# A change to a kernel

A Trainium2 kernel in Tile for eight cores. Each change is traced through the code before it is run; then its result is given, and at the end why.

## The inputs

From the reference program:

~~~python
kernel_name = 'mk_seq_preln_d1_jaxref_r8_9670b2'
~~~

The reference program's inputs, by name, type and shape, before any split over the cores:

~~~text
L0_attn_x: bfloat16 [16, 256, 128]
L0_attn_Wq: bfloat16 [128, 128]
L0_attn_Wk: bfloat16 [128, 128]
L0_attn_Wv: bfloat16 [128, 128]
L0_attn_Wo: bfloat16 [128, 128]
L0_ffn_Wqkv: bfloat16 [6, 128, 3072]
L0_ffn_q_scale: bfloat16 [6, 64]
L0_ffn_k_scale: bfloat16 [6, 64]
L0_ffn_Wo: bfloat16 [6, 1024, 128]
L0_ffn_ln_g: bfloat16 [6, 128]
L0_ffn_ln_b: bfloat16 [6, 128]
L0_ffn_W1: bfloat16 [6, 128, 682]
L0_ffn_b1: bfloat16 [6, 682]
L0_ffn_W2: bfloat16 [6, 341, 128]
L0_ffn_b2: bfloat16 [6, 128]
~~~

## The kernel

This version passes the check below.

~~~python
import contextlib
import math
import ml_dtypes
import numpy as np
from concourse import bass, mybir
from concourse.alu_op_type import AluOpType as Alu
F32 = mybir.dt.float32
BF = mybir.dt.bfloat16
Act = mybir.ActivationFunctionType
AX = mybir.AxisListType
DEPTH = 6
NEG = -1.0e30
def input_shard_spec():
    return {"L0_attn_x": (("core_a", "core_b", "hbm"), None, None)}
def _consts():
    cols = {}
    parts = []
    def add(name, arr):
        a = np.zeros((128, arr.shape[1]), np.float32)
        a[: arr.shape[0]] = arr
        o = sum(p.shape[1] for p in parts)
        cols[name] = (o, arr.shape[1])
        parts.append(a)
    add("ident", np.eye(128))
    add("ones", np.full((128, 128), 1.0 / 128))
    add("center", np.eye(128) - 1.0 / 128)
    p = np.arange(128)
    add("tri", np.where(p[None, :] > p[:, None], NEG, 0))
    E4 = np.zeros((128, 2, 32))
    for which in range(2):
        for half in range(2):
            E4[half * 64:(half + 1) * 64, which, 2 * half + which] = 1
    add("E", E4.reshape(128, 64))
    pm = np.zeros((128, 128))
    pm[p, p ^ 32] = 1
    add("perm", pm)
    m = np.zeros((128, 2, 4, 2, 32), np.float32)
    a = p % 32
    b = np.arange(32)
    m[:, :, :, 0, :] = np.where(b[None, :] < a[:, None], NEG, 0)[:, None, None]
    m[:, :, :, 1, :] = np.where(b[None, :] > a[:, None], NEG, 0)[:, None, None]
    m[:32, 0, :, 0, :] = NEG
    add("lmask", m.reshape(128, 512))
    return np.concatenate(parts, 1).astype(ml_dtypes.bfloat16), cols
def _rope():
    half = np.arange(0, 64, 2, dtype=np.float64)
    inv = 1.0 / 10000.0 ** (half / 64)
    t = np.arange(256, dtype=np.float64)
    fr = t[:, None] * inv[None, :]
    base = (half + 0.4 * 64) / (1.4 * 64)
    power = (t - 128) / 16
    sc = base[None, :] ** power[:, None]
    cos, sin = np.cos(fr), np.sin(fr)
    out = np.zeros((128, 4, 256), np.float32)
    for which in range(2):
        s = sc if which == 0 else 1.0 / sc
        C = np.concatenate([cos * s, cos * s], 1).T
        S = np.concatenate([sin * s, -sin * s], 1).T
        out[:64, 2 * which] = C
        out[64:, 2 * which] = C
        out[:64, 2 * which + 1] = S
        out[64:, 2 * which + 1] = S
    kb = np.full((128, 1), 0.5 * math.log(LNS), np.float32)
    for c in range(4):
        kb[[32 * c, 32 * c + 2]] += math.log(8.0)
    cap = np.full((128, 1), 1e12, np.float32)
    for c in range(4):
        cap[[32 * c, 32 * c + 2]] *= 8.0
    tiny = np.full((128, 1), LNS * 1e-33, np.float32)
    return np.concatenate([out.reshape(128, 1024), kb, cap, tiny], 1).astype(np.float32)
def kernel(tc, ins, outs):
    with contextlib.ExitStack() as es:
        _Kernel(tc, ins, outs, es).run()
CH = [(0, 128), (128, 256), (341, 469), (469, 597), (256, 341), (597, 682)]
LNS = 65536.0
class _Kernel:
    def __init__(self, tc, ins, outs, es):
        self.tc, self.nc, self.ins, self.out = tc, tc.nc, ins, outs[0]
        self.cst = es.enter_context(tc.sbuf_pool(name="cst", bufs=1))
        self.wp = es.enter_context(tc.sbuf_pool(name="wp", bufs=2))
        self.dr = es.enter_context(tc.tile_pool(name="dr", bufs=2, space=bass.MemoryType.DRAM))
        self.ps = es.enter_context(tc.psum_pool(name="ps", bufs=3))
        self.wk = es.enter_context(tc.sbuf_pool(name="wk", bufs=2))
        self.W = {}
        self.cur = 0
        self.last_tab = None
        self.at = [(-1, 0), (-1, 0)]
        self.ready = 0
    def bank(self, tag, name, dt=F32):
        bufs = BANKS[tag]
        return self.ps.tile([128, 512 if dt == F32 else 1024], dt, name="%s_%d" % (name, self.cur), tag="ps_" + tag, bufs=bufs)
    def tab_op(self, ins):
        if self.last_tab is not None:
            self.tc.add_manual_dep(ins.ins, self.last_tab.ins.name, mybir.DependencyInfo(
                mybir.DependencyClass.NoSync, mybir.DependencyReason.DATA), reason="table order")
        self.last_tab = ins
        return ins
    def act(self, *a, **k):
        return self.tab_op(self.nc.scalar.activation(*a, **k))
    def C(self, name, rows=128):
        o, n = self.cc[name]
        return self.cb[:rows, o:o + n]
    def eng(self, e):
        return {"v": self.nc.vector, "p": self.nc.gpsimd, "s": self.nc.scalar}[e]
    def copy(self, e, dst, src):
        if e == "s":
            self.nc.scalar.copy(dst, src)
        else:
            self.eng(e).tensor_copy(dst, src)
    def queue(self, e):
        return {"y": self.nc.sync, "p": self.nc.gpsimd, "s": self.nc.scalar}[e]
    def pc(self, i, l):
        return self.pcol[:, i, l:l + 1]
    def setup(self):
        nc, ins, cst = self.nc, self.ins, self.cst
        cb_np, self.cc = _consts()
        cdram = nc.inline_tensor(cb_np, name="cbf")
        rdram = nc.inline_tensor(_rope(), name="rope")
        self.tab_op(nc.scalar.preload_act_table_set("natural_log_exp_and_others"))
        self.xrow = cst.tile([128, 2, 2, 128], BF, name="xrow")
        self.cb = cst.tile([128, cb_np.shape[1]], BF, name="cb")
        self.w0 = cst.tile([128, 4, 128], BF, name="w0")
        nc.sync.dma_start(self.xrow[:, 0], ins["L0_attn_x"][0, :, :].rearrange("(p i) d -> p i d", i=2))
        nc.scalar.dma_start(self.cb[:, 0:512], cdram[:, 0:512])
        for i, n in enumerate(["Wq", "Wk", "Wv", "Wo"]):
            (nc.sync if i % 2 else nc.scalar).dma_start(self.w0[:, i, :], ins["L0_attn_" + n][:, :])
        nc.sync.dma_start(self.xrow[:, 1], ins["L0_attn_x"][1, :, :].rearrange("(p i) d -> p i d", i=2))
        nc.sync.dma_start(self.cb[:, 512:], cdram[:, 512:])
        prow = cst.tile([6, 64 + 64 + 128 + 128 + 682 + 128], BF, name="prow")
        off = 0
        poff = {}
        for key, src, n in (("qs", "L0_ffn_q_scale", 64), ("ks", "L0_ffn_k_scale", 64), ("g", "L0_ffn_ln_g", 128),
                            ("b", "L0_ffn_ln_b", 128), ("b1", "L0_ffn_b1", 682), ("b2", "L0_ffn_b2", 128)):
            poff[key] = off
            nc.gpsimd.dma_start(prow[:, off:off + n], ins[src][:, :])
            off += n
        self.prow, self.poff = prow, poff
        rope = cst.tile([128, 1027], F32, name="rope")
        self.rope = rope[:, 0:1024].rearrange("p (a b c) -> p a b c", a=2, b=2)
        self.kb = rope[:, 1024:1027]
        self.load_layer(0)
        nc.sync.dma_start(rope[:], rdram[:, :])
        self.load_layer(1)
        self.epsb = cst.tile([128, 1], F32, name="epsb")
        nc.vector.memset(self.epsb[:], 1e-5)
        self.xs = {}
        for b in range(2):
            for k in range(2):
                t = cst.tile([128, 256], BF, name="xs%d%d" % (b, k))
                nc.vector.memset(t[64:128, 0:1], 0.0)
                self.xs[b, k] = t
        self.x1 = [cst.tile([128, 256], F32, name="x1_%d" % b) for b in range(2)]
        self.sres = [cst.tile([128, 256], F32, name="sres%d" % b) for b in range(2)]
        self.mine = [cst.tile([128, 256], BF, name="mine%d" % b) for b in range(2)]
        self.w0T = cst.tile([128, 4, 128], BF, name="w0T")
        self.w0p = cst.tile([128, 2, 16, 32], BF, name="w0p")
        nc.vector.memset(self.w0p[:], 0.0)
    def params(self):
        nc = self.nc
        pst = self.bank("s", "pst")
        self.pcol = self.cst.tile([128, 11, 6], F32, name="pcol")
        self.lnb = self.cst.tile([128, 6], BF, name="lnb")
        specs = [(i, h, k, 0, 64) for i, k in enumerate(("qs", "ks")) for h in (0, 64)]
        specs += [(2, 0, "g", 0, 128), (3, 0, "b", 0, 128), (4, 0, "b2", 0, 128)]
        specs += [(5 + i, 0, "b1", a, b) for i, (a, b) in enumerate(CH)]
        for i, o, k, a, b in specs:
            nc.tensor.matmul(pst[o:o + b - a, i * 6:i * 6 + 6], self.prow[:, self.poff[k] + a:self.poff[k] + b],
                             self.ident[:6, :6], start=True, stop=True)
        nc.vector.tensor_copy(self.pcol[:, 0:9, :], pst[:, 0:54].rearrange("p (a b) -> p a b", b=6))
        nc.vector.tensor_copy(self.pcol[:85, 9:11, :], pst[:85, 54:66].rearrange("p (a b) -> p a b", b=6))
        nc.vector.tensor_copy(self.lnb[:], self.pcol[:, 3, :])
    def load_layer(self, l):
        if l >= DEPTH:
            return
        nc, wp, ins = self.nc, self.wp, self.ins
        q = self.queue(PLACE["wq"] if l > 1 else "y")
        w = {}
        w["qkv"] = wp.tile([128, 3072], BF, name="qkv")
        q.dma_start(w["qkv"][:], ins["L0_ffn_Wqkv"][l, :, :])
        w["o"] = wp.tile([128, 8, 128], BF, name="wo")
        src = ins["L0_ffn_Wo"][l, :, :].rearrange("(g j d) n -> j d g n", g=4, j=4)
        for j in range(4):
            half, k = j // 2, j % 2
            q.dma_start(w["o"][half * 64:half * 64 + 64, k * 4:k * 4 + 4, :], src[j])
        w["1"] = wp.tile([128, 682], BF, name="w1")
        q.dma_start(w["1"][:], ins["L0_ffn_W1"][l, :, :])
        w["2"] = wp.tile([128, 3, 128], BF, name="w2")
        q.dma_start(w["2"][:, 0:2, :], ins["L0_ffn_W2"][l, 0:256, :].rearrange("(c p) n -> p c n", p=128))
        q.dma_start(w["2"][:85, 2, :], ins["L0_ffn_W2"][l, 256:341, :])
        self.W[l] = w
    def prep_layer(self, l, eng):
        if l >= DEPTH:
            return
        self.ready = l + 1
        nc, wp, w = self.nc, self.wp, self.W[l]
        w["tab"] = wp.tile([128, 2, 2, 256], BF, name="tab", bufs=2)
        for i in (1, 0):
            eng.tensor_scalar(w["tab"][:, i], self.rope[:, i], self.pc(i, l), None, Alu.mult)
        w["1g"] = wp.tile([128, 682], BF, name="w1g", bufs=2)
        eng.tensor_scalar(w["1g"][:], w["1"][:], self.pc(2, l), None, Alu.mult)
        pb = self.bank("s", "pb")
        for i, (a, b) in enumerate(CH):
            nc.tensor.matmul(pb[:b - a, i:i + 1], w["1"][:, a:b], self.lnb[:, l:l + 1], start=True, stop=True)
        w["bias"] = wp.tile([128, 6], F32, name="bias")
        nc.vector.tensor_tensor(w["bias"][:, 0:4], pb[:, 0:4], self.pcol[:, 5:9, l], Alu.add)
        nc.vector.tensor_tensor(w["bias"][:85, 4:6], pb[:85, 4:6], self.pcol[:85, 9:11, l], Alu.add)
    def ahead(self):
        n = len(self.W)
        if n < DEPTH and min(self.at) >= (n - 2, len(STEPS) - 1) and self.at[0] >= (n - 1, AHEAD[0]):
            self.load_layer(n)
        n = self.ready
        if 2 <= n < len(self.W) and self.at[0] >= (n - 1, AHEAD[1]):
            self.prep_layer(n, self.eng(PLACE["prep"][2]))
    def layernorm(self, b, src_b, src_sub, out_dt):
        nc, wk = self.nc, self.wk
        pm = self.bank(TAG["pm"], "pm")
        if out_dt == BF:
            nc.tensor.matmul(pm[:, 0:256], self.center, src_b, start=True, stop=True)
            xc = pm[:, 0:256]
        else:
            nc.tensor.matmul(pm[:, 0:256], self.ones, src_b, start=True, stop=True)
            xc = wk.tile([128, 256], out_dt, name="xc%d" % b, bufs=1)
            nc.vector.tensor_tensor(xc[:], src_sub, pm[:, 0:256], Alu.subtract)
        sq = wk.tile([128, 256], BF, name="lnsq%d" % b)
        if out_dt == BF or PLACE["lnsq"][0] == "s":
            nc.scalar.activation(sq[:], xc[:], Act.Square)
        else:
            nc.vector.tensor_tensor(sq[:], xc[:], xc[:], Alu.mult)
        nc.tensor.matmul(pm[:, 256:512], self.ones, sq[:], start=True, stop=True)
        ve = wk.tile([128, 256], F32, name="ve%d" % b, bufs=1)
        self.act(ve[:], pm[:, 256:512], Act.Ln, bias=self.epsb[:])
        rs = wk.tile([128, 256], out_dt, name="rs%s%d" % ("f" if out_dt == F32 else "b", b), bufs=1)
        self.act(rs[:], ve[:], Act.Exp, scale=-0.5)
        return xc, rs
    def shift(self, b, k):
        nc, xs, s = self.nc, self.xs[b, k], self.sres[b]
        self.copy(PLACE["shift"][2 * k], xs[0:64, :], s[0:64, :])
        self.copy(PLACE["shift"][2 * k + 1], xs[64:128, 1:256], s[64:128, 0:255])
        return xs
    def w0_prep(self):
        nc = self.nc
        pw = self.bank("s", "pw", BF)
        for i in range(4):
            nc.tensor.transpose(pw[:, i * 128:(i + 1) * 128], self.w0[:, i, :], self.ident)
        nc.vector.tensor_copy(self.w0T[:], pw[:, 0:512].rearrange("p (a b) -> p a b", a=4))
        nc.vector.tensor_copy(self.w0p[:, :, :, 0:8], self.w0T[:, 0:2, :].rearrange("p a (h d) -> p a h d", d=8))
    def first(self, b):
        nc, wk, ident = self.nc, self.wk, self.ident
        pxt = self.bank("s", "pxt", BF)
        for i in range(2):
            nc.tensor.transpose(pxt[:, i * 128:(i + 1) * 128], self.xrow[:, b, i, :], ident)
        x0 = wk.tile([128, 256], F32, name="x0_%d" % b, bufs=1)
        xb0 = wk.tile([128, 256], BF, name="xb0_%d" % b, bufs=1)
        pv_ = pxt[:, 0:256].rearrange("p (i q) -> p q i", i=2)
        nc.vector.tensor_copy(xb0[:].rearrange("p (q i) -> p q i", i=2), pv_)
        nc.scalar.copy(x0[:].rearrange("p (q i) -> p q i", i=2), pv_)
        yield 1.0
        xc, rs = self.layernorm(b, xb0[:], x0[:], BF)
        xn = wk.tile([128, 256], BF, name="xn0_%d" % b, bufs=1)
        nc.vector.tensor_tensor(xn[:], xc[:], rs[:], Alu.mult)
        yield 1.5
        if b == 0:
            self.w0_prep()
        qkT = wk.tile([128, 2, 4, 256], BF, name="qkT%d" % b, bufs=1, tag="kt%d" % b)
        for g2 in range(2):
            for which in range(2):
                pq = self.bank(TAG["pq"], "pq")
                for k in range(2):
                    g = g2 * 2 + k
                    nc.tensor.matmul(pq[:, k * 256:(k + 1) * 256],
                                     self.w0p[:, which, 4 * g:4 * g + 4, :].rearrange("p a b -> p (a b)"), xn[:],
                                     start=True, stop=True)
                dst = qkT[:, which, 2 * g2:2 * g2 + 2, :].rearrange("p a b -> p (a b)")
                f = 1.0 if which else 1.0 / math.sqrt(8.0)
                if PLACE["qk0"][2 * g2 + which] == "s":
                    nc.scalar.activation(dst, pq[:], Act.Copy, scale=f)
                else:
                    nc.vector.tensor_scalar(dst, pq[:], f, None, Alu.mult)
            yield L0["proj"]
        v9 = wk.tile([128, 2, 16, 9], BF, name="v9_%d" % b, bufs=1)
        nc.gpsimd.memset(v9[:], 1.0)
        pvv = self.bank(TAG["pvv"], "pvv")
        for t in range(2):
            nc.tensor.matmul(pvv[:, t * 128:(t + 1) * 128], xn[:, t * 128:(t + 1) * 128], self.w0T[:, 2, :],
                             start=True, stop=True)
        nc.vector.tensor_copy(v9[:, :, :, 0:8], pvv[:, 0:256].rearrange("p (t h d) -> p t h d", t=2, d=8))
        yield 0.5
        po = self.bank("o", "po0")
        nmx = wk.tile([128, 16, 3], F32, name="nmx%d" % b, bufs=1)
        nm1 = wk.tile([128, 16], F32, name="nm1_%d" % b, bufs=1)
        S, P = {}, {}
        def scores(h):
            s = S[h] = self.bank(TAG["s0"][h % 4], "s0")
            g, j = h // 4, h % 4
            r = slice(32 * j, 32 * j + 8)
            tri2 = self.C("tri").unsqueeze(1).to_broadcast([128, 2, 128])
            nc.tensor.matmul(s[:, 0:512].rearrange("p (a b) -> p a b", b=256)[:, :, 0:128], self.ident, tri2, start=True,
                             stop=False, skip_group_check=True)
            nc.tensor.matmul(s[:, 0:128], qkT[r, 0, g, 0:128], qkT[r, 1, g, 0:128], start=False, stop=False,
                             skip_group_check=True)
            nc.tensor.matmul(s[:, 128:384], qkT[r, 0, g, 128:256], qkT[r, 1, g, 0:256], start=False, stop=True,
                             skip_group_check=True)
            nc.vector.tensor_reduce(nmx[:, h, :], s[:, 0:384].rearrange("p (a b) -> p a b", a=3), AX.X, Alu.max,
                                    negate=True)
            self.eng(PLACE["nm1"][h]).tensor_tensor(nm1[:, h:h + 1], nmx[:, h, 1:2], nmx[:, h, 2:3], Alu.min)
        def soft(h):
            if h % 2 == 0:
                P[h // 2] = wk.tile([128, 1024], BF, name="P0_%d" % b, tag="P%d" % b)[:, 0:768].rearrange("p (a b) -> p a b", a=2)
            p = P[h // 2]
            s = S.pop(h)
            self.act(p[:, h % 2, 0:128], s[:, 0:128], Act.Exp, bias=nmx[:, h, 0:1])
            self.act(p[:, h % 2, 128:384], s[:, 128:384], Act.Exp, bias=nm1[:, h:h + 1])
        def pv(hp):
            p = P.pop(hp)
            ptp = self.bank("s", "ptp", BF)
            for i in range(6):
                nc.tensor.transpose(ptp[:, i * 128:(i + 1) * 128], p[:, i // 3, (i % 3) * 128:(i % 3 + 1) * 128],
                                    ident)
            pt = wk.tile([128, 1280], BF, name="pt0_%d" % b, tag="PT%d" % b)[:, 0:768].rearrange("p (a b) -> p a b", a=2)
            dst = pt.rearrange("p a b -> p (a b)")
            self.copy(PLACE["pt0"][hp], dst, ptp[:, 0:768])
            for k in range(2):
                h = 2 * hp + k
                o0 = po[:, h * 9:h * 9 + 9]
                o1 = po[:, 144 + h * 9:144 + h * 9 + 9]
                nc.tensor.matmul(o0, pt[:, k, 0:128], v9[:, 0, h, :], start=True, stop=True)
                nc.tensor.matmul(o1, pt[:, k, 128:256], v9[:, 0, h, :], start=True, stop=False)
                nc.tensor.matmul(o1, pt[:, k, 256:384], v9[:, 1, h, :], start=False, stop=True)
        d1, d2 = L0["lag"]
        for h in range(16 + d2):
            if h < 16:
                scores(h)
            if d1 <= h < 16 + d1:
                soft(h - d1)
            if h >= d2 and (h - d2) % 2 == 0 and h - d2 < 16:
                pv((h - d2) // 2)
            yield L0["head"]
        aT = wk.tile([128, 256], BF, name="aT%d" % b, bufs=1)
        pat = self.bank("s", "pat", BF)
        rd = wk.tile([128, 2, 16], F32, name="rd0_%d" % b, bufs=1)
        pov = po[:, 0:288].rearrange("p (t h d) -> p t h d", t=2, d=9)
        nc.vector.reciprocal(rd[:], pov[:, :, :, 8])
        ar = wk.tile([128, 2, 16, 8], BF, name="ar0_%d" % b, bufs=1)
        for t in range(2):
            nc.vector.tensor_tensor(ar[:, t], pov[:, t, :, 0:8], rd[:, t].unsqueeze(2).to_broadcast([128, 16, 8]),
                                    Alu.mult)
            nc.tensor.transpose(pat[:, t * 128:(t + 1) * 128], ar[:, t].rearrange("p h d -> p (h d)"), ident)
        nc.vector.tensor_copy(aT[:], pat[:, 0:256])
        yield 1.0
        py0 = self.bank("s", "py0")
        nc.tensor.matmul(py0[:, 0:256], self.w0T[:, 3, :], aT[:], start=True, stop=True)
        x1 = self.x1[b]
        nc.vector.tensor_tensor(x1[:], x0[:], py0[:, 0:256], Alu.add)
        nc.vector.tensor_copy(xb0[:], x1[:])
        yield 1.0
        xc, rs = self.layernorm(b, xb0[:], x1[:], F32)
        nc.vector.tensor_tensor(self.sres[b][:], xc[:], rs[:], Alu.mult)
        yield 1.0
    def layer(self, b, l):
        nc, wk, ident, w = self.nc, self.wk, self.ident, self.W[l]
        qkv, tab = w["qkv"], w["tab"]
        xs = self.shift(b, 0)
        yield 0.5
        kt = wk.tile([128, 8, 256], BF, name="kt%d" % b, bufs=1, tag="kt%d" % b)
        qt = wk.tile([128, 8, 256], BF, name="qt%d" % b, bufs=1)
        raws, sqs, rbs = {}, {}, {}
        def raw(which, c2):
            gp = c2 // 2
            if gp not in sqs:
                sqs[gp] = wk.tile([128, 2, 4, 256], BF, name="sq%d" % b, bufs=1)
            p = self.bank(TAG["pA"], "pA")
            for k in range(2):
                base = 1024 * which + (2 * c2 + k) * 128
                nc.tensor.matmul(p[:, k * 256:(k + 1) * 256], qkv[:, base:base + 128], xs[:], start=True, stop=True)
            a = raws[which, c2] = wk.tile([128, 2, 256], BF, name="a%d" % b, bufs=8)
            self.copy(PLACE["a"][2 * c2 + which], a[:].rearrange("p a b -> p (a b)"), p[:])
            sq = sqs[gp][:, which, 2 * (c2 % 2):2 * (c2 % 2) + 2, :]
            e = PLACE["sq"][2 * c2 + which]
            if e == "s":
                nc.scalar.activation(sq.rearrange("p a b -> p (a b)"), p[:], Act.Square)
            else:
                self.eng(e).tensor_tensor(sq, a[:], a[:], Alu.mult)
        def rr(gp):
            sq = sqs.pop(gp)
            pss = self.bank(TAG["pss"], "pss")
            for which in range(2):
                for c4 in range(4):
                    nc.tensor.matmul(pss[32 * c4:32 * c4 + 32, 0:256], self.C("E")[:, which * 32:which * 32 + 32],
                                     sq[:, which, c4, :], start=(which == 0), stop=(which == 1), skip_group_check=True)
            ln = wk.tile([128, 256], F32, name="lnss%d" % b)
            self.act(ln[:], pss[:, 0:256], Act.Ln, scale=LNS, bias=self.kb[:, 2:3])
            r = wk.tile([128, 256], BF, name="r%d" % b)
            self.act(r[:], ln[:], Act.Exp, scale=-0.5, bias=self.kb[:, 0:1])
            nc.vector.tensor_scalar(r[:], r[:], self.kb[:, 1:2], None, Alu.min)
            rd = self.dr.tile([128, 256], BF, name="rd%d" % b)
            self.queue(PLACE["rq"][0]).dma_start(rd[:], r[:])
            rb = rbs[gp] = wk.tile([128, 4, 2, 256], BF, name="rb%d" % b, bufs=2)
            rv = rd[:].rearrange("(c x w) t -> x c (w t)", x=16, w=2)
            for hh in range(2):
                self.queue(PLACE["rq"][1 + hh]).dma_start(rb[64 * hh:64 * hh + 64].rearrange("p c w t -> p c (w t)"),
                                  rv[hh].unsqueeze(0).to_broadcast([64, 4, 512]))
        def rot(which, c2):
            a = raws.pop((which, c2))
            o = 2 * (c2 % 2)
            rb = rbs[c2 // 2][:, o:o + 2, which, :]
            mode = PLACE["rot"][2 * c2 + which]
            if mode != "o":
                ar = wk.tile([128, 2, 256], BF, name="ar%d" % b, bufs=2)
                self.eng(mode).tensor_tensor(ar[:], a[:], rb, Alu.mult)
                a = ar
            u = wk.tile([128, 2, 2, 256], BF, name="u%d" % b, bufs=3)
            self.eng(PLACE["u"][2 * c2 + which]).tensor_tensor(u[:], a[:].unsqueeze(1).to_broadcast([128, 2, 2, 256]),
                                    tab[:, which].unsqueeze(2).to_broadcast([128, 2, 2, 256]), Alu.mult)
            p = self.bank(TAG["pR"], "pR")
            nc.tensor.matmul(p[:], ident, u[:, 0].rearrange("p a b -> p (a b)"), start=True, stop=False)
            nc.tensor.matmul(p[:], self.C("perm"), u[:, 1].rearrange("p a b -> p (a b)"), start=False, stop=True)
            dst = (qt if which == 0 else kt)[:, 2 * c2:2 * c2 + 2, :]
            if mode != "o":
                nc.scalar.copy(dst.rearrange("p a b -> p (a b)"), p[:])
            else:
                nc.vector.tensor_tensor(dst, rb, p[:].rearrange("p (a b) -> p a b", a=2), Alu.mult)
        v4 = wk.tile([128, 8, 256], BF, name="v4_%d" % b, bufs=1)
        wv = qkv[:, 2048:3072].rearrange("p (g j d) -> p j g d", g=4, j=4)
        def values(w2):
            pv = self.bank(TAG["pv4"], "pv4")
            for wi in range(2):
                for j in range(4):
                    wd = 2 * w2 + wi
                    nc.tensor.matmul(pv[32 * j:32 * j + 32, wi * 256:wi * 256 + 256],
                                     xs[:, 32 * wd:32 * wd + 32], wv[:, j], start=True, stop=True)
            self.copy(PLACE["v4"][w2], v4[:, 2 * w2:2 * w2 + 2, :].rearrange("p a b -> p (a b)"), pv[:])
        Ps, Pns, PTs, Ss = {}, {}, {}, {}
        def s1(gp, half):
            pS = self.bank("s", "pS")
            nc.tensor.matmul(pS[:], ident, self.C("lmask"), start=True, stop=False, skip_group_check=True)
            hp = slice(64 * half, 64 * half + 64)
            for wd in range(8):
                t, gq = wd // 4, wd % 4
                for c4 in range(4):
                    c = 4 * gp + c4
                    col = (t * 4 + c4) * 64
                    o = slice(32 * gq, 32 * gq + 32)
                    lo = 32 if wd == 0 else 0
                    nc.tensor.matmul(pS[o, col + lo:col + 64], qt[hp, c, 32 * wd:32 * wd + 32],
                                     kt[hp, c, 32 * wd - 32 + lo:32 * wd + 32], start=False, stop=False,
                                     skip_group_check=True)
            nm = wk.tile([128, 8], BF, name="nm%d" % b)
            nc.vector.tensor_reduce(nm[:], pS[:].rearrange("p (a b) -> p a b", b=64), AX.X, Alu.max, negate=True)
            Ss[gp, half] = pS, nm
        def s2(gp, half):
            pS, nm = Ss.pop((gp, half))
            if half == 0:
                Ps[gp] = wk.tile([128, 1024], BF, name="P%d" % b, tag="P%d" % b)[:].rearrange("p (x a h b) -> p x a h b", x=2, a=8, h=2)
            P = Ps[gp]
            nc.tensor.matmul(pS[:], ident, nm[:].unsqueeze(2).to_broadcast([128, 8, 64]), start=False, stop=True,
                             skip_group_check=True)
            self.act(P[:, :, :, half, :].rearrange("p x a b -> p a x b"),
                     pS[:].rearrange("p (a x b) -> p a x b", a=8, x=2), Act.Exp)
        def norm(gp, half):
            eng = self.eng(PLACE["pn"][2 * gp + half])
            P = Ps[gp]
            if half == 0:
                Pns[gp] = wk.tile([128, 2, 8, 2, 32], BF, name="Pn%d" % b)
            den = wk.tile([128, 8], F32, name="den%d" % b)
            if PLACE["den"][2 * gp + half] == "v":
                nc.vector.tensor_reduce(den[:], P[:, :, :, half, :].rearrange("p x a b -> p a x b"), AX.XY, Alu.add)
            else:
                pp = wk.tile([128, 8, 32], F32, name="pp%d" % b)
                nc.gpsimd.tensor_tensor(pp[:], P[:, 0, :, half, :], P[:, 1, :, half, :], Alu.add)
                nc.vector.tensor_reduce(den[:], pp[:], AX.X, Alu.add)
            rden = wk.tile([128, 8], F32, name="rden%d" % b)
            nc.vector.reciprocal(rden[:], den[:])
            eng.tensor_tensor(Pns[gp][:, :, :, half, :].rearrange("p x a b -> p a x b"),
                              P[:, :, :, half, :].rearrange("p x a b -> p a x b"),
                              rden[:].unsqueeze(2).unsqueeze(3).to_broadcast([128, 8, 2, 32]), Alu.mult)
        def trans(gp):
            Pn = Pns.pop(gp)
            pT = self.bank("s", "pT", BF)
            PT = wk.tile([128, 1280], BF, name="PT%d" % b, tag="PT%d" % b)
            for x_ in range(2):
                for t in range(2):
                    for gh in range(2):
                        a = (t * 2 + gh) * 2
                        o = gh * 512 + (1 - x_) * 256 + t * 128
                        nc.tensor.transpose(pT[:, o:o + 128], Pn[:, x_, a:a + 2, :, :].rearrange("p a h b -> p (a h b)"),
                                            ident)
            for k in range(2):
                self.copy(PLACE["pt"][2 * gp + k], PT[:, 512 * k:512 * k + 512], pT[:, 512 * k:512 * k + 512]) if PLACE["pt"][2 * gp] != PLACE["pt"][2 * gp + 1] else None
            if PLACE["pt"][2 * gp] == PLACE["pt"][2 * gp + 1]:
                self.copy(PLACE["pt"][2 * gp], PT[:, 0:1024], pT[:])
            PTs[gp] = PT
        OT = wk.tile([128, 2, 4, 256], BF, name="OT%d" % b, bufs=1)
        def pvs(gp):
            PT = PTs.pop(gp)
            pO = [self.bank("o", "pO%d" % k) for k in range(2)]
            for gh in range(2):
                g = 2 * gp + gh
                for wd in range(8):
                    for j in range(4):
                        r = slice(32 * j, 32 * j + 32)
                        st = v4[r, wd, g * 64:g * 64 + 64]
                        po = pO[j % 2][64 * (j // 2):64 * (j // 2) + 64, gh * 256:(gh + 1) * 256]
                        base = gh * 512 + 32 * wd
                        if wd == 7:
                            mv = PT[r, base:base + 32]
                            o_ = po[:, 32 * wd:32 * wd + 32]
                        else:
                            mv = PT[r, base:base + 576].rearrange("p (a k) -> p a k", k=288)[:, :, 0:32]
                            o_ = po[:, 32 * wd:32 * wd + 64].rearrange("p (a k) -> p a k", a=2)
                        nc.tensor.matmul(o_, st, mv, start=(wd == 0 and gh == 0), stop=(wd == 7),
                                         skip_group_check=True)
            for k in range(2):
                self.copy(PLACE["ot"][2 * gp + k], OT[:, k, 2 * gp:2 * gp + 2, :].rearrange("p a b -> p (a b)"), pO[k][:])
        sres = self.sres[b]
        def proj():
            py = self.bank(TAG["py"], "py")
            for i in range(4):
                nc.tensor.matmul(py[:, 0:256], w["o"][:, (i // 2) * 4 + i % 2, :], OT[:, i // 2, i % 2, :], start=(i == 0), stop=False)
            for i in range(4):
                nc.tensor.matmul(py[:, 0:256], w["o"][:, (i // 2) * 4 + 2 + i % 2, :], OT[:, i // 2, 2 + i % 2, :], start=False, stop=(i == 3))
            nc.vector.tensor_tensor(sres[:], sres[:], py[:, 0:256], Alu.add)
        box = {}
        def ln():
            x2 = self.shift(b, 1)
            xc, rs = self.layernorm(b, x2[:], x2[:], BF)
            xn = wk.tile([128, 256], BF, name="xn%d" % b, bufs=1)
            nc.vector.tensor_tensor(xn[:], xc[:], rs[:], Alu.mult)
            box["xn"] = xn
        def ffn1():
            xn = box["xn"]
            hid = wk.tile([128, 3, 256], BF, name="hid%d" % b, bufs=1)
            pags, ges = [], []
            for i, (ia, ig) in enumerate(((0, 2), (1, 3), (4, 5))):
                (a0, a1), (g0, g1) = CH[ia], CH[ig]
                n = a1 - a0
                pag = self.bank(TAG["pag"], "pag")
                nc.tensor.matmul(pag[:n, 256:512], w["1g"][:, g0:g1], xn[:], start=True, stop=True)
                nc.tensor.matmul(pag[:n, 0:256], w["1g"][:, a0:a1], xn[:], start=True, stop=True)
                ge = wk.tile([128, 256], BF, name="ge%d" % b, bufs=3)
                self.act(ge[:n], pag[:n, 256:512], Act.Gelu, bias=w["bias"][:n, ig:ig + 1])
                nc.vector.scalar_tensor_tensor(hid[:n, i, :], pag[:n, 0:256], w["bias"][:n, ia:ia + 1], ge[:n], Alu.add,
                                               Alu.mult)
            self.tab_op(nc.scalar.preload_act_table_set("natural_log_exp_and_others"))
            box["hid"] = hid
        def ffn2():
            hid = box["hid"]
            pf = self.bank(TAG["pf"], "pf")
            for i, n in enumerate((128, 128, 85)):
                nc.tensor.matmul(pf[:, 0:256], w["2"][:n, i, :], hid[:n, i, :], start=(i == 0), stop=(i == 2))
            nc.vector.scalar_tensor_tensor(sres[:], pf[:, 0:256], self.pc(4, l), sres[:], Alu.add, Alu.add)
        do = {"raw": raw, "rr": rr, "val": values, "rot": rot, "s1": s1, "s2": s2, "norm": norm, "trans": trans, "pvs": pvs,
              "proj": proj, "ln": ln, "ffn1": ffn1, "ffn2": ffn2}
        for i, (name, *args, cost) in enumerate(STEPS):
            do[name](*args)
            self.at[b] = (l, i)
            self.ahead()
            yield cost
    def last(self, b):
        nc, wk = self.nc, self.wk
        fin = wk.tile([128, 2, 128], BF, name="fin%d" % b, bufs=1)
        tv = lambda t: t[:].rearrange("p (q i) -> p i q", i=2)
        nc.vector.tensor_tensor(fin[:], tv(self.x1[b]), tv(self.sres[b]), Alu.add)
        pfin = self.bank("s", "pfin", BF)
        for i in range(2):
            nc.tensor.transpose(pfin[:, i * 128:(i + 1) * 128], fin[:, i, :], self.ident)
        nc.vector.tensor_copy(self.mine[b][:], pfin[:, 0:256])
        self.gather(b)
        yield 1.0
    def stream(self, b):
        yield from self.first(b)
        for l in range(DEPTH):
            yield from self.layer(b, l)
        yield from self.last(b)
    def run(self):
        nc, tc = self.nc, self.tc
        self.setup()
        self.ident, self.ones, self.center = self.C("ident"), self.C("ones"), self.C("center")
        def extra(g):
            first = True
            n = 0
            for c in g:
                yield c
                n += 1
                if n == L0["prep"][0]:
                    self.params()
                if n == L0["prep"][1]:
                    self.prep_layer(0, self.eng(PLACE["prep"][0]))
                if n == L0["prep"][2]:
                    self.prep_layer(1, self.eng(PLACE["prep"][1]))
        streams = [extra(self.stream(0)), self.stream(1)]
        t = [0.0, OFFSET]
        while streams[0] is not None or streams[1] is not None:
            b = min((i for i in range(2) if streams[i] is not None), key=lambda i: t[i])
            try:
                self.cur = b
                t[b] += next(streams[b])
            except StopIteration:
                streams[b] = None
    def gather(self, b):
        nc, tc = self.nc, self.tc
        every = self.cst.tile([128, 8, 256], BF, name="every%d" % b)
        with tc.collective(replica_groups=[list(range(8))], shared_outs=[every[:]], sems=1) as col:
            (recv,) = col.sems
            col.remote_dma_broadcast_einops(every[:], self.mine[b][:], remote_sem=recv, repeat="R p f -> S p R f")
            col.wait_inc(recv, 16, acquire=[every[:]])
        nc.sync.dma_start(self.out[:, :, :].rearrange("(r s) (p i) d -> s p r (i d)", s=2, i=2)[b], every[:])
OFFSET = 8.0
L0 = {"proj": 1.0, "head": 1.0, "lag": (2, 4), "prep": (14, 14, 14)}
AHEAD = [12, 20]
TAG = {"pm": "u", "pq": "u", "pvv": "u", "pA": "u", "pss": "u", "pR": "u", "pv4": "u", "py": "u", "pag": "u", "pf": "u",
       "s0": "uuuu"}
BANKS = {"u": 3, "s": 2, "o": 2, "w": 1}
PLACE = {"shift": "vvvv", "a": "ssssssss", "sq": "svsvsvsv", "u": "vvvvvvpp", "v4": "ssss", "pt": "vvvv", "ot": "ssss",
         "rq": "yyy", "wq": "y", "pn": "pppv",
         "rot": "oooooooo", "qk0": "svsv", "nm1": "v" * 16, "pt0": "vvsvvsvv", "prep": "vpp", "lnsq": "ss", "den": "vvvv"}
STEPS = [
    ("raw", 1, 0, 1.2), ("raw", 0, 0, 1.2), ("raw", 1, 1, 1.2), ("raw", 0, 1, 1.2), ("rr", 0, 0.0),
    ("raw", 1, 2, 1.2), ("raw", 0, 2, 1.2), ("raw", 1, 3, 1.2), ("raw", 0, 3, 1.2), ("rr", 1, 0.0),
    ("val", 0, 0.8), ("val", 1, 0.8), ("rot", 1, 0, 1.2), ("rot", 0, 0, 1.2), ("rot", 1, 1, 1.2), ("rot", 0, 1, 1.2),
    ("s1", 0, 0, 0.0), ("rot", 1, 2, 1.2), ("s1", 0, 1, 0.0), ("s2", 0, 0, 0.0), ("rot", 0, 2, 1.2), ("s2", 0, 1, 0.0),
    ("norm", 0, 0, 0.0), ("rot", 1, 3, 1.2), ("norm", 0, 1, 0.0), ("rot", 0, 3, 1.2), ("trans", 0, 0.8),
    ("s1", 1, 0, 0.0), ("s1", 1, 1, 0.0), ("val", 2, 1.0), ("s2", 1, 0, 0.0), ("val", 3, 1.0), ("s2", 1, 1, 0.0),
    ("norm", 1, 0, 1.0), ("pvs", 0, 1.0), ("norm", 1, 1, 1.0), ("trans", 1, 1.0), ("pvs", 1, 1.0),
    ("proj", 1.0), ("ln", 1.0), ("ffn1", 1.5), ("ffn2", 1.0),
]
~~~

## The check

Each version is built for the chip and then run in the instruction-level simulator with its race detector on. The run must end, and the outputs must be finite and agree with the reference within bounds. A version can fail by a data race, a semaphore race, a deadlock, NaN or inf, wrong values, a read of memory that it has not written, or a refusal by the build. The simulator fills memory that was never written with NaN and refuses most reads of bytes that still belong to an earlier tile. Tile gives a tile its slot at its first write; tiles of one tag take their slots in the order in which the code first writes them, while other ready work may be reordered; a deadlock over slots is found when the kernel is built. The race detector takes semaphore waits and drains, with what follows from them, as order. Queue order serves between TensorE's matmuls and transposes, except in the row-tile case below; on another engine it does not order a compute instruction's write after an earlier compute instruction's read, whatever the distance. It also counts as data races, when nothing orders them, two engines on one PSUM bank and 32-partition quadrant, reads included; two matmuls from different row tiles of one tiling mode into one bank and quadrant; and two Pool instructions in which different Q7 cores both read or both write the same 16 partitions, the cores being counted from each operand's start partition. A wait on an engine's compute instruction covers its earlier compute instructions. Most reads of SBUF or PSUM bytes last written under another tensor's name are refused, padding included.

## Change 1, to the kernel above

~~~diff
--- before.py
+++ after.py
@@ -289,20 +289,23 @@
         nmx = wk.tile([128, 16, 3], F32, name="nmx%d" % b, bufs=1)
         nm1 = wk.tile([128, 16], F32, name="nm1_%d" % b, bufs=1)
         S, P = {}, {}
-        def scores(h):
-            s = S[h] = self.bank(TAG["s0"][h % 4], "s0")
-            g, j = h // 4, h % 4
-            r = slice(32 * j, 32 * j + 8)
+        def scores(h0):
             tri2 = self.C("tri").unsqueeze(1).to_broadcast([128, 2, 128])
-            nc.tensor.matmul(s[:, 0:512].rearrange("p (a b) -> p a b", b=256)[:, :, 0:128], self.ident, tri2, start=True,
-                             stop=False, skip_group_check=True)
-            nc.tensor.matmul(s[:, 0:128], qkT[r, 0, g, 0:128], qkT[r, 1, g, 0:128], start=False, stop=False,
-                             skip_group_check=True)
-            nc.tensor.matmul(s[:, 128:384], qkT[r, 0, g, 128:256], qkT[r, 1, g, 0:256], start=False, stop=True,
-                             skip_group_check=True)
-            nc.vector.tensor_reduce(nmx[:, h, :], s[:, 0:384].rearrange("p (a b) -> p a b", a=3), AX.X, Alu.max,
-                                    negate=True)
-            self.eng(PLACE["nm1"][h]).tensor_tensor(nm1[:, h:h + 1], nmx[:, h, 1:2], nmx[:, h, 2:3], Alu.min)
+            hs = (h0, h0 + 1)
+            for h in hs:
+                s = S[h] = self.bank(TAG["s0"][h % 4], "s0")
+                nc.tensor.matmul(s[:, 0:512].rearrange("p (a b) -> p a b", b=256)[:, :, 0:128], self.ident, tri2, start=True,
+                                 stop=False, skip_group_check=True)
+            for lo, hi, q in ((0, 128, 0), (128, 384, 128)):
+                for h in hs:
+                    g, j = h // 4, h % 4
+                    r = slice(32 * j, 32 * j + 8)
+                    nc.tensor.matmul(S[h][:, lo:hi], qkT[r, 0, g, q:q + 128], qkT[r, 1, g, 0:hi - lo], start=False,
+                                     stop=(lo > 0), skip_group_check=True)
+            for h in hs:
+                nc.vector.tensor_reduce(nmx[:, h, :], S[h][:, 0:384].rearrange("p (a b) -> p a b", a=3), AX.X, Alu.max,
+                                        negate=True)
+                self.eng(PLACE["nm1"][h]).tensor_tensor(nm1[:, h:h + 1], nmx[:, h, 1:2], nmx[:, h, 2:3], Alu.min)
         def soft(h):
             if h % 2 == 0:
                 P[h // 2] = wk.tile([128, 1024], BF, name="P0_%d" % b, tag="P%d" % b)[:, 0:768].rearrange("p (a b) -> p a b", a=2)
@@ -328,7 +331,7 @@
                 nc.tensor.matmul(o1, pt[:, k, 256:384], v9[:, 1, h, :], start=False, stop=True)
         d1, d2 = L0["lag"]
         for h in range(16 + d2):
-            if h < 16:
+            if h < 16 and h % 2 == 0:
                 scores(h)
             if d1 <= h < 16 + d1:
                 soft(h - d1)
@@ -550,7 +553,7 @@
             nc.vector.scalar_tensor_tensor(sres[:], pf[:, 0:256], self.pc(4, l), sres[:], Alu.add, Alu.add)
         do = {"raw": raw, "rr": rr, "val": values, "rot": rot, "s1": s1, "s2": s2, "norm": norm, "trans": trans, "pvs": pvs,
               "proj": proj, "ln": ln, "ffn1": ffn1, "ffn2": ffn2}
-        for i, (name, *args, cost) in enumerate(STEPS):
+        for i, (name, *args, cost) in enumerate((STEPS, STEPS1)[b]):
             do[name](*args)
             self.at[b] = (l, i)
             self.ahead()
@@ -604,22 +607,53 @@
             col.remote_dma_broadcast_einops(every[:], self.mine[b][:], remote_sem=recv, repeat="R p f -> S p R f")
             col.wait_inc(recv, 16, acquire=[every[:]])
         nc.sync.dma_start(self.out[:, :, :].rearrange("(r s) (p i) d -> s p r (i d)", s=2, i=2)[b], every[:])
-OFFSET = 8.0
-L0 = {"proj": 1.0, "head": 1.0, "lag": (2, 4), "prep": (14, 14, 14)}
-AHEAD = [12, 20]
-TAG = {"pm": "u", "pq": "u", "pvv": "u", "pA": "u", "pss": "u", "pR": "u", "pv4": "u", "py": "u", "pag": "u", "pf": "u",
-       "s0": "uuuu"}
-BANKS = {"u": 3, "s": 2, "o": 2, "w": 1}
-PLACE = {"shift": "vvvv", "a": "ssssssss", "sq": "svsvsvsv", "u": "vvvvvvpp", "v4": "ssss", "pt": "vvvv", "ot": "ssss",
-         "rq": "yyy", "wq": "y", "pn": "pppv",
-         "rot": "oooooooo", "qk0": "svsv", "nm1": "v" * 16, "pt0": "vvsvvsvv", "prep": "vpp", "lnsq": "ss", "den": "vvvv"}
-STEPS = [
-    ("raw", 1, 0, 1.2), ("raw", 0, 0, 1.2), ("raw", 1, 1, 1.2), ("raw", 0, 1, 1.2), ("rr", 0, 0.0),
-    ("raw", 1, 2, 1.2), ("raw", 0, 2, 1.2), ("raw", 1, 3, 1.2), ("raw", 0, 3, 1.2), ("rr", 1, 0.0),
-    ("val", 0, 0.8), ("val", 1, 0.8), ("rot", 1, 0, 1.2), ("rot", 0, 0, 1.2), ("rot", 1, 1, 1.2), ("rot", 0, 1, 1.2),
-    ("s1", 0, 0, 0.0), ("rot", 1, 2, 1.2), ("s1", 0, 1, 0.0), ("s2", 0, 0, 0.0), ("rot", 0, 2, 1.2), ("s2", 0, 1, 0.0),
-    ("norm", 0, 0, 0.0), ("rot", 1, 3, 1.2), ("norm", 0, 1, 0.0), ("rot", 0, 3, 1.2), ("trans", 0, 0.8),
-    ("s1", 1, 0, 0.0), ("s1", 1, 1, 0.0), ("val", 2, 1.0), ("s2", 1, 0, 0.0), ("val", 3, 1.0), ("s2", 1, 1, 0.0),
-    ("norm", 1, 0, 1.0), ("pvs", 0, 1.0), ("norm", 1, 1, 1.0), ("trans", 1, 1.0), ("pvs", 1, 1.0),
-    ("proj", 1.0), ("ln", 1.0), ("ffn1", 1.5), ("ffn2", 1.0),
-]
+OFFSET = 15.0
+L0 = {'proj': 1.5, 'head': 0.7, 'lag': [1, 5], 's': 'u', 'prep': [13, 16, 22]}
+AHEAD = [2, 20]
+TAG = {'pA': 'u',
+ 'pR': 'u',
+ 'pag': 'u',
+ 'pf': 'u',
+ 'pm': 'u',
+ 'pq': 'u',
+ 'pss': 'u',
+ 'pv4': 'u',
+ 'pvv': 'u',
+ 'py': 'u',
+ 's0': 'uuuw'}
+BANKS = {'u': 3, 's': 2, 'o': 2, 'w': 1}
+PLACE = {'a': 'sssssvss',
+ 'den': 'vvvv',
+ 'lnsq': 'vs',
+ 'nm1': 'vvvvvvvvvvvvvvvv',
+ 'ot': 'sssv',
+ 'pn': 'pppv',
+ 'prep': 'vpp',
+ 'pt': 'ssvs',
+ 'pt0': 'vvvvvvvs',
+ 'qk0': 'svsv',
+ 'rot': 'oooooopo',
+ 'rq': 'ypy',
+ 'shift': 'vsvs',
+ 'sq': 'vpsvsvsv',
+ 'u': 'vpvvvvpp',
+ 'v4': 'vsss',
+ 'wq': 'y'}
+STEPS = [('raw', 1, 1, 1.2), ('raw', 1, 0, 1.2), ('raw', 0, 0, 1.2), ('raw', 0, 1, 1.2), ('rr', 0, 0.0),
+ ('raw', 1, 2, 1.2), ('raw', 0, 2, 1.2), ('raw', 1, 3, 0.7), ('val', 0, 1.3), ('raw', 0, 3, 1.2),
+ ('rr', 1, 0.0), ('rot', 1, 1, 1.2), ('rot', 1, 0, 1.2), ('rot', 0, 0, 1.2), ('val', 1, 0.8),
+ ('rot', 0, 1, 1.2), ('s1', 0, 0, 0.0), ('rot', 0, 2, 0.7), ('rot', 1, 2, 1.2), ('s1', 0, 1, 0.0),
+ ('rot', 1, 3, 1.2), ('s2', 0, 0, 0.0), ('s2', 0, 1, 0.0), ('norm', 0, 0, 0.0), ('rot', 0, 3, 1.2),
+ ('norm', 0, 1, 0.0), ('s1', 1, 1, 0.0), ('s1', 1, 0, 0.0), ('s2', 1, 0, 0.0), ('val', 3, 1.0),
+ ('val', 2, 1.0), ('trans', 0, 0.8), ('s2', 1, 1, 0.0), ('norm', 1, 0, 2.0), ('pvs', 0, 1.0),
+ ('norm', 1, 1, 1.0), ('trans', 1, 1.0), ('pvs', 1, 1.0), ('proj', 1.0), ('ln', 1.0), ('ffn1', 1.5),
+ ('ffn2', 1.0)]
+STEPS1 = [('raw', 0, 0, 1.2), ('raw', 1, 1, 1.2), ('raw', 1, 0, 1.2), ('raw', 0, 1, 1.2), ('rr', 0, 0.0),
+ ('raw', 1, 2, 1.2), ('raw', 0, 2, 1.2), ('raw', 1, 3, 0.7), ('val', 0, 1.3), ('raw', 0, 3, 1.2),
+ ('rr', 1, 0.0), ('rot', 1, 1, 1.2), ('rot', 1, 0, 1.2), ('rot', 0, 0, 1.2), ('val', 1, 0.8),
+ ('rot', 0, 1, 1.2), ('s1', 0, 0, 0.0), ('rot', 0, 2, 0.7), ('s1', 0, 1, 0.0), ('rot', 1, 3, 1.2),
+ ('s2', 0, 0, 0.0), ('rot', 1, 2, 1.2), ('s2', 0, 1, 0.0), ('norm', 0, 0, 0.0), ('rot', 0, 3, 1.2),
+ ('norm', 0, 1, 0.0), ('s1', 1, 1, 0.0), ('s1', 1, 0, 0.0), ('s2', 1, 0, 0.0), ('val', 3, 1.0),
+ ('val', 2, 1.0), ('trans', 0, 0.8), ('s2', 1, 1, 0.0), ('norm', 1, 0, 2.0), ('pvs', 0, 1.0),
+ ('norm', 1, 1, 1.0), ('trans', 1, 1.0), ('pvs', 1, 1.0), ('proj', 1.0), ('ln', 1.0), ('ffn1', 1.5),
+ ('ffn2', 1.0)]
~~~

### Trace

1. Hunks in order.
 - `scores(h0)` handles two heads: two PSUM tiles of `TAG["s0"]`, masks first, then score matmuls alternating between the tiles, then the reductions.
 - The head loop calls it for even `h` only.
 - Stream 1 takes `STEPS1`.
 - Constants: `OFFSET` 15, lag `[1, 5]`, prep counts 13/16/22, `AHEAD` `[2, 20]`, head `h % 4 == 3` on tag `w`, new engine letters, new step orders.

2. Score matmuls. For h0=0 the mask goes to S[0] and S[1] with `start=True`, covering columns 0:128 and 256:384. Then `lo=0,hi=128,q=0` uses queries 0:128 and keys 0:128. `lo=128,hi=384,q=128` uses queries 128:256 and keys 0:256. These are the old operands. Columns 128:256 have cleared bits and are overwritten, while 256:384 accumulate on the mask, as the Trainium skill's PSUM page states. The middle pair 6,7 has g=1, j=2,3; the last, 14,15, has g=3.

3. Do row tiles collide? S[0] uses row tile 0 and S[1] row tile 32, but they are separate tiles and hence separate banks. Within one bank the two score matmuls share one row tile, and the mask matmul uses all 128 rows, another tiling mode. No score tile gets two row tiles of one mode.

4. PSUM slots for scores. Banks are u 3 + s 2 + o 2 + w 1 = 8 of 2 KiB, exactly PSUM.
 - h=0: S0, S1 on `u`; h=1: soft(0); h=2: S2 on `u`, S3 on `w`, then soft(1).
 - h=3: soft(2); h=4: S4, S5 on `u`, then soft(3) frees `w`; h=6: S6 `u`, S7 `w`.
 - At h=14: S13 and S14 on `u`, S15 on `w`; soft(15) comes at h=16.
 At most two `u` per stream. Stream 0's heads start at 1+1.5+3+0.5 = 6.0 and end at 20.7; stream 1's start at 21.0, so the loops do not overlap. A layer step needs one `u` at a time, its tile ending inside the step. Three suffice, and `w` has one user at a time.

5. Lag and the `P` tag, two slots. P0 is made at h=1, P1 at h=3, P2 at h=5 by soft(4), while `pv(0)` comes later in that same trip. Does P2's wait for P0 close a cycle? P0 is released by `pv(0)`'s transposes, which read P0 and write `ptp` on tag `s`. They need nothing from soft(4). Nothing is emitted between the two calls, and no earlier `s` tile hangs behind soft(4): each is released by instructions outside the `tab_op` chain. The transposes are ready work and may go first. The last call is pv(7) at h=19 of a loop to 20. Closed.

6. `po0` and tag `o`. Stream 1's `po0` is first written at 21+3.5 = 24.5 and read last after 35.7. Stream 0's layer 0 starts at 23.7 and its first `pvs`, which wants both `o` slots, comes near 49.3. No overlap in code order.

7. Prep counts. `first` yields 5 times before the heads, 21 in them, 3 after: 29. `params` at 13, layer 0 at 16, layer 1 at 22 all fall inside `first`, with `pcol` and `lnb` written before use. The layer's read of `w["tab"]` finds the key.

8. Step order by data. `s1(0,0)` needs c2 = 0,1 of q and k: in both lists the four rots precede it. `s1(1,1)` needs c2 = 2,3: `rot` (0,2), (1,2), (1,3), (0,3) all precede it in both lists. `Ps[gp]` is made at half 0: `s2(1,0)` precedes `s2(1,1)`. `Pns` likewise with norm. Values 0 to 3 precede `pvs(0)`. `sqs` has one slot, and `rr(0)` precedes the gp=1 raws. Eight `a` tiles fill eight slots.

9. Tag `s`, two slots for both streams. Both layers cost 34.1, so stream 1 trails by 15. Including the opening 0.5, stream 0 holds pS00 over 16.5–19.6, pS01 over 18.4–19.6, pS11 over 20.8–23.6; pS10 ends at 20.8 and pT needs one at 22.8. Stream 1 is then at phase 1.5 to 8.6, raws and `rr(0)`, no `s`. Stream 1's windows fall at stream-0 phases 31.5–34.6 and, next layer, 1.7–4.5, where stream 0 uses none. In its own window, pS11 plus pT makes two.

10. A third `s` tile: `prep_layer` fires in stream 0 after index 20, now `rot(1,3)` at 18.4, with pS00 and pS01 both live. Can `pb` stall the chain? `s2(0,0)`, emitted later, needs pS00, its `nm` and earlier activations, and none reads `pb` or `w["bias"]` of the next layer. It may run first and free a slot. No cycle.

11. Weight slots. `load_layer(2)` needs both streams past layer 0; stream 1 ends there at stream-0 phase about 14.0 of layer 1, before 18.4. So the weights are listed when prep fires, and layer 0's `tab`, `w1g` and `qkv` have had their last reader emitted.

12. Engine letters.
 - `sq` index 1 and `rot` index 6 on Pool read SBUF `a`, `rb` only, with all operands at partition 0; the `u` at index 6 is also Pool on the same partitions, and Tile adds the waits.
 - In that rot, `ar` is written whole before `u` reads it; `nc.scalar.copy` then moves p to `qt`. Partner rows p^32 share one head's `rb`, so scaling before the rotation is equal up to rounding.
 - `shift` on Activation copies rows 64:128; column 0 stays the memset zero.
 - `lnsq` "v" multiplies the SBUF `xc` in the F32 path.
 - `rq` puts one broadcast on the Pool queue: a plain DMA from DRAM tile `rd`, with waits from Tile.

13. `pt` "ssvs": gp=1 now splits, Vector reading pT columns 0:512 and Activation 512:1024 of one bank. Is this a bank conflict? Tile puts an order between two engines on one bank of one tensor. `ot` at gp=1 reads two different banks.

14. Space. `ar%d` adds 2 × 1024 B per stream, 4 KiB. Constants near 29.7 kB, weights near 27.5 kB and work tiles near 148.7 kB give about 205.9 kB against about 208 KiB usable per the Trainium skill's SBUF page: about 7 kB free.

15. The end. `last(0)` is emitted at stream 1's phase 19.1, with only pS01 live, so `pfin` has a slot. The gather is untouched.

16. Weighing: no data, slot or bank fault was followed to a failure. The riskiest new access is the third holder of a two-slot tag, `P` at h=5 and `pb` at index 20. Each closes because the releasing work reads nothing from the waiting tile and may run ahead. The forecast is a pass, with residual risk in slot scheduling.

Verdict before the run: it passes the check (chance of passing: 85 in 100).

### Result

The version passed the check.

## Why change 1 passed

A near version deadlocked:

~~~text
concourse.bass_interp.DeadlockException: Deadlock detected!
Tile pm_1_289 (needed by I-290, InstMatmult from kernel.py::218) is waiting for a slot of tag 'ps_u' of pool 'ps' (bufs=3); all of that tag's slots are held by s0_0_237, s0_0_259, s0_0_261.
Tile qkv_2153 (needed by I-2154, InstDMACopy from kernel.py::179) is waiting for a slot of tag 'qkv' (without tag= or offset=, a tile's tag is its name) of pool 'wp' (bufs=2); all of that tag's slots are held by qkv_128, qkv_141.
[cut]
~~~

From that version to this one (the hunks that bear on the fault; one other is left out):

~~~diff
--- before.py
+++ after.py
@@ -611,23 +608,52 @@
             col.wait_inc(recv, 16, acquire=[every[:]])
         nc.sync.dma_start(self.out[:, :, :].rearrange("(r s) (p i) d -> s p r (i d)", s=2, i=2)[b], every[:])
-OFFSET = 8.0
-L0 = {"proj": 1.0, "head": 1.0, "lag": (2, 4), "prep": (14, 14, 14)}
-AHEAD = [12, 20]
-TAG = {"pm": "u", "pq": "u", "pvv": "u", "pA": "u", "pss": "u", "pR": "u", "pv4": "u", "py": "u", "pag": "u", "pf": "u",
-       "s0": "uuuu"}
-BANKS = {"u": 3, "s": 2, "o": 2, "w": 1}
-PLACE = {"shift": "vvvv", "a": "ssssssss", "sq": "svsvsvsv", "u": "vvvvvvpp", "v4": "ssss", "pt": "vvvv", "ot": "ssss",
-         "rq": "yyy", "wq": "y", "pn": "pppv",
-         "rot": "oooooooo", "qk0": "svsv", "nm1": "v" * 16, "pt0": "vvsvvsvv", "prep": "vpp", "lnsq": "ss", "den": "vvvv"}
-STEPS = [
-    ("raw", 1, 0, 1.2), ("raw", 0, 0, 1.2), ("raw", 1, 1, 1.2), ("raw", 0, 1, 1.2), ("rr", 0, 0.0),
-    ("raw", 1, 2, 1.2), ("raw", 0, 2, 1.2), ("raw", 1, 3, 1.2), ("raw", 0, 3, 1.2), ("rr", 1, 0.0),
-    ("val", 0, 0.8), ("val", 1, 0.8), ("rot", 1, 0, 1.2), ("rot", 0, 0, 1.2), ("rot", 1, 1, 1.2), ("rot", 0, 1, 1.2),
-    ("s1", 0, 0, 0.0), ("rot", 1, 2, 1.2), ("s1", 0, 1, 0.0), ("s2", 0, 0, 0.0), ("rot", 0, 2, 1.2), ("s2", 0, 1, 0.0),
-    ("norm", 0, 0, 0.0), ("rot", 1, 3, 1.2), ("norm", 0, 1, 0.0), ("rot", 0, 3, 1.2), ("trans", 0, 0.8),
-    ("s1", 1, 0, 0.0), ("s1", 1, 1, 0.0), ("val", 2, 1.0), ("s2", 1, 0, 0.0), ("val", 3, 1.0), ("s2", 1, 1, 0.0),
-    ("norm", 1, 0, 1.0), ("pvs", 0, 1.0), ("norm", 1, 1, 1.0), ("trans", 1, 1.0), ("pvs", 1, 1.0),
-    ("proj", 1.0), ("ln", 1.0), ("ffn1", 1.5), ("ffn2", 1.0),
-]
-STEPS1 = list(STEPS)
-WARM = ()
+OFFSET = 15.0
+L0 = {'proj': 1.5, 'head': 0.7, 'lag': [1, 5], 's': 'u', 'prep': [13, 16, 22]}
+AHEAD = [2, 20]
+TAG = {'pA': 'u',
+ 'pR': 'u',
+ 'pag': 'u',
+ 'pf': 'u',
+ 'pm': 'u',
+ 'pq': 'u',
+ 'pss': 'u',
+ 'pv4': 'u',
+ 'pvv': 'u',
+ 'py': 'u',
+ 's0': 'uuuw'}
+BANKS = {'u': 3, 's': 2, 'o': 2, 'w': 1}
+PLACE = {'a': 'sssssvss',
+ 'den': 'vvvv',
+ 'lnsq': 'vs',
+ 'nm1': 'vvvvvvvvvvvvvvvv',
+ 'ot': 'sssv',
+ 'pn': 'pppv',
+ 'prep': 'vpp',
+ 'pt': 'ssvs',
+ 'pt0': 'vvvvvvvs',
+ 'qk0': 'svsv',
+ 'rot': 'oooooopo',
+ 'rq': 'ypy',
+ 'shift': 'vsvs',
+ 'sq': 'vpsvsvsv',
+ 'u': 'vpvvvvpp',
+ 'v4': 'vsss',
+ 'wq': 'y'}
+STEPS = [('raw', 1, 1, 1.2), ('raw', 1, 0, 1.2), ('raw', 0, 0, 1.2), ('raw', 0, 1, 1.2), ('rr', 0, 0.0),
+ ('raw', 1, 2, 1.2), ('raw', 0, 2, 1.2), ('raw', 1, 3, 0.7), ('val', 0, 1.3), ('raw', 0, 3, 1.2),
+ ('rr', 1, 0.0), ('rot', 1, 1, 1.2), ('rot', 1, 0, 1.2), ('rot', 0, 0, 1.2), ('val', 1, 0.8),
+ ('rot', 0, 1, 1.2), ('s1', 0, 0, 0.0), ('rot', 0, 2, 0.7), ('rot', 1, 2, 1.2), ('s1', 0, 1, 0.0),
+ ('rot', 1, 3, 1.2), ('s2', 0, 0, 0.0), ('s2', 0, 1, 0.0), ('norm', 0, 0, 0.0), ('rot', 0, 3, 1.2),
+ ('norm', 0, 1, 0.0), ('s1', 1, 1, 0.0), ('s1', 1, 0, 0.0), ('s2', 1, 0, 0.0), ('val', 3, 1.0),
+ ('val', 2, 1.0), ('trans', 0, 0.8), ('s2', 1, 1, 0.0), ('norm', 1, 0, 2.0), ('pvs', 0, 1.0),
+ ('norm', 1, 1, 1.0), ('trans', 1, 1.0), ('pvs', 1, 1.0), ('proj', 1.0), ('ln', 1.0), ('ffn1', 1.5),
+ ('ffn2', 1.0)]
+STEPS1 = [('raw', 0, 0, 1.2), ('raw', 1, 1, 1.2), ('raw', 1, 0, 1.2), ('raw', 0, 1, 1.2), ('rr', 0, 0.0),
+ ('raw', 1, 2, 1.2), ('raw', 0, 2, 1.2), ('raw', 1, 3, 0.7), ('val', 0, 1.3), ('raw', 0, 3, 1.2),
+ ('rr', 1, 0.0), ('rot', 1, 1, 1.2), ('rot', 1, 0, 1.2), ('rot', 0, 0, 1.2), ('val', 1, 0.8),
+ ('rot', 0, 1, 1.2), ('s1', 0, 0, 0.0), ('rot', 0, 2, 0.7), ('s1', 0, 1, 0.0), ('rot', 1, 3, 1.2),
+ ('s2', 0, 0, 0.0), ('rot', 1, 2, 1.2), ('s2', 0, 1, 0.0), ('norm', 0, 0, 0.0), ('rot', 0, 3, 1.2),
+ ('norm', 0, 1, 0.0), ('s1', 1, 1, 0.0), ('s1', 1, 0, 0.0), ('s2', 1, 0, 0.0), ('val', 3, 1.0),
+ ('val', 2, 1.0), ('trans', 0, 0.8), ('s2', 1, 1, 0.0), ('norm', 1, 0, 2.0), ('pvs', 0, 1.0),
+ ('norm', 1, 1, 1.0), ('trans', 1, 1.0), ('pvs', 1, 1.0), ('proj', 1.0), ('ln', 1.0), ('ffn1', 1.5),
+ ('ffn2', 1.0)]
~~~

The place most easily broken is the three-slot tag `u` during the paired heads.

In the near version (`"lag": (2, 4)`, `"s0": "uuuu"`, `OFFSET = 8.0`), stream 0's heads start at 5.0. At h=4, time 9.0, `scores(4)` takes two tiles and `soft(2)` frees one, so heads 3, 4 and 5 hold all three slots. They are likely the message's `s0_0_237`, `s0_0_259` and `s0_0_261`. Stream 1's layernorm, also at 9.0, is emitted next and asks for `pm_1_289`. `soft(3)` would free a slot, but `tab_op` chains its `Exp` behind that layernorm's `Ln`, which needs `pm`. That is the cycle. The `qkv_2153` line is likely a consequence, since the layers that release those weights never run.

Here `'lag': [1, 5]` runs `soft(h - 1)` in each trip and `'s0': 'uuuw'` moves every fourth head off `u`. A trip takes at most two `u` slots, and one remains for `pm`. `OFFSET = 15.0` puts that layernorm at 16.0, after trip 14, when only head 14 holds `u`. Which of the three settings would suffice alone was not run. The `WARM = ()` line is dropped as well; no printed line reads it.

Of the deciding rule, the tile order per tag is stated in the check and the NoSync chain is in the code; the message shows the full tag and the waiting `pm`.

On a chip. No chip run of this version is shown, and a pass in the simulator leaves that open.

The trace in hindsight. Step 4 decided it: "At most two `u` per stream" recounts correctly, with S1 and S2 at h=2, S4 and S5 at h=4, S5 and S6 at h=6. Step 9's list of stream 1's work at phase 1.5 to 8.6 omits `val(0)` at 8.4, which takes a `u` tile and no `s` tile. What step 4 left out is that stream 1's layernorm and `pq` tiles fall inside stream 0's head loop, from 16.0 on; it compared only the two head loops and the layer steps. It also did not join the slot count to the `tab_op` chain, which step 5 did for `P`. Step 16 ranked `P` and `pb` as riskiest, while the near version broke on `u`. The pass settles the doubts of steps 5, 10 and 14 for the build and simulator. No step rested on left-out lines.

To carry over. When a change allocates PSUM tiles in pairs ahead of their consumer, count the slots held after every trip, including the other stream's requests there. Then check whether a forced order such as `tab_op` puts the freeing instruction behind the waiting one.
